# First full version of a gated cross-attention and FP8 feed-forward block, hand-synchronised across five engines

A Trainium2 kernel in raw Bass, reviewed for correctness before it was run.

## The reference

~~~python
import numpy as np
import jax
import jax.numpy as jnp
def _softmax(x, axis=-1):
    return jax.nn.softmax(x, axis=axis)
def _gelu(x):
    return jax.nn.gelu(x, approximate=True)
def _silu(x):
    return jax.nn.silu(x)
def _sigmoid(x):
    return jax.nn.sigmoid(x)
def _layernorm(x, axis=-1, eps=1e-05):
    m = jnp.mean(x, axis=axis, keepdims=True)
    v = jnp.var(x, axis=axis, keepdims=True)
    return (x - m) / jnp.sqrt(v + eps)
def _scatter_add(tgt, idx, src, axis=0):
    return tgt.at[idx].add(src)
def _segment_sum(src, seg, n):
    return jax.ops.segment_sum(src, seg, n)
kernel_name = 'mk_flamingo_gated_d1_seqx_r8_660eb1'
def setup_inputs(seed: int=0):
    np.random.seed(seed)
    _w = jnp.asarray
    def _rec_inputs():
        import jax
        import jax.numpy as jnp
        _rk = jax.random.key(seed)
        x = -0.000125 + 0.9999 * jax.random.normal(jax.random.fold_in(_rk, 1), (2, 256, 512), jnp.float32)
        _lenS = 256 - jax.random.randint(jax.random.fold_in(_rk, 7), (2,), 0, max(1, 256 // 4) + 1, jnp.int32)
        _lenS2 = 512 - jax.random.randint(jax.random.fold_in(_rk, 8), (2,), 0, max(1, 512 // 4) + 1, jnp.int32)
        _ctx_4096P = jax.random.normal(jax.random.fold_in(_rk, 11), (2, 16, 512), jnp.float32)
        _ctx_4096c = jax.random.dirichlet(jax.random.fold_in(_rk, 511), 0.3 * jnp.ones((16,), jnp.float32), (2, 512))
        _ctx_4096t = jnp.einsum('bsk,bkd->bsd', _ctx_4096c, _ctx_4096P)
        _ctx_4096t = _ctx_4096t * jax.lax.rsqrt(jnp.mean(jnp.square(_ctx_4096t)) + 1e-12) * 0.953939
        ctx_4096 = -5.72187e-05 + 0.999849 * (_ctx_4096t + 0.3 * jax.random.normal(jax.random.fold_in(_rk, 611), (2, 512, 512), jnp.float32))
        _g = jax.random.normal(jax.random.fold_in(_rk, 9001), (2, 1), jnp.float32)
        _g = jnp.sign(_g) * jnp.maximum(jnp.abs(_g), 1.0) + (_g == 0) * 1.0
        g_xattn = _g[0]
        g_ffn = _g[1]
        return (x, ctx_4096, g_xattn, g_ffn)
    x, ctx_4096, g_xattn, g_ffn = _rec_inputs()
    def _L0_xattn_setup():
        import jax, jax.numpy as jnp
        import numpy as np
        QMIN = 0.0
        QMAX = 255.0
        def fake_quant(x, scale, zp):
            s = scale.reshape(())
            z = zp.reshape(())
            q = jnp.clip(jnp.round(x / s + z), QMIN, QMAX)
            return (q - z) * s
        key = jax.random.key(seed)
        k1, k2 = jax.random.split(key)
        B, M, K, N = (4, 256, 512, 512)
        x1 = jax.random.normal(k1, (B, M, K), dtype=jnp.float32)
        x2 = jax.random.normal(k2, (B, K, N), dtype=jnp.float32)
        x1_scale = jnp.full((1,), 8.0 / 255.0, dtype=jnp.float32)
        x1_zp = jnp.full((1,), 128.0, dtype=jnp.float32)
        x2_scale = jnp.full((1,), 8.0 / 255.0, dtype=jnp.float32)
        x2_zp = jnp.full((1,), 128.0, dtype=jnp.float32)
        return {'x1': x1, 'x2': x2, 'x1_scale': x1_scale, 'x1_zp': x1_zp, 'x2_scale': x2_scale, 'x2_zp': x2_zp}
    _L0_xattn_all = _L0_xattn_setup()
    _L0_xattn_in = {k: v for k, v in _L0_xattn_all.items() if k in ('x1_scale', 'x1_zp', 'x2_scale', 'x2_zp')}
    del _L0_xattn_all
    def _L0_ffn_setup():
        import jax, jax.numpy as jnp
        import numpy as np
        FP8_MAX = 448.0
        CHUNK = 128
        def _quant_dequant_fp8(x):
            M, K = x.shape
            C = K // CHUNK
            xr = x.reshape(M, C, CHUNK)
            amax = jnp.max(jnp.abs(xr), axis=-1, keepdims=True)
            scale = jnp.maximum(amax, 0.0001) / FP8_MAX
            q = (xr / scale).astype(jnp.float8_e4m3fn)
            deq = q.astype(jnp.float32) * scale
            return deq.reshape(M, K)
        key = jax.random.key(seed)
        k0, k1, k2, k3, k4 = jax.random.split(key, 5)
        B, L, H, I = (2, 512, 512, 1792)
        X0 = jax.random.normal(k0, (B, L, H), dtype=jnp.float32)
        W0 = (jax.random.normal(k1, (I, H), dtype=jnp.float32) * 0.02).astype(jnp.bfloat16)
        bias0 = (jax.random.normal(k2, (I,), dtype=jnp.float32) * 0.02).astype(jnp.bfloat16)
        W1 = (jax.random.normal(k3, (H, I), dtype=jnp.float32) * 0.02).astype(jnp.bfloat16)
        bias1 = (jax.random.normal(k4, (H,), dtype=jnp.float32) * 0.02).astype(jnp.bfloat16)
        return {'X0': X0, 'W0': W0, 'bias0': bias0, 'W1': W1, 'bias1': bias1}
    _L0_ffn_all = _L0_ffn_setup()
    _L0_ffn_in = {k: v for k, v in _L0_ffn_all.items() if k in ('W0', 'bias0', 'W1', 'bias1')}
    del _L0_ffn_all
    return {'x': x, 'ctx_4096': ctx_4096, 'g_xattn': g_xattn, 'g_ffn': g_ffn, 'L0_xattn_x1_scale': _L0_xattn_in['x1_scale'], 'L0_xattn_x1_zp': _L0_xattn_in['x1_zp'], 'L0_xattn_x2_scale': _L0_xattn_in['x2_scale'], 'L0_xattn_x2_zp': _L0_xattn_in['x2_zp'], 'L0_ffn_W0': _L0_ffn_in['W0'], 'L0_ffn_bias0': _L0_ffn_in['bias0'], 'L0_ffn_W1': _L0_ffn_in['W1'], 'L0_ffn_bias1': _L0_ffn_in['bias1']}
def reference(x, ctx_4096, g_xattn, g_ffn, L0_xattn_x1_scale, L0_xattn_x1_zp, L0_xattn_x2_scale, L0_xattn_x2_zp, L0_ffn_W0, L0_ffn_bias0, L0_ffn_W1, L0_ffn_bias1):
    import jax
    import jax.numpy as jnp
    def _L0_xattn_ref(x1, x2, x1_scale, x1_zp, x2_scale, x2_zp):
        import jax, jax.numpy as jnp
        import numpy as np
        QMIN = 0.0
        QMAX = 255.0
        def fake_quant(x, scale, zp):
            s = scale.reshape(())
            z = zp.reshape(())
            q = jnp.clip(jnp.round(x / s + z), QMIN, QMAX)
            return (q - z) * s
        q1 = fake_quant(x1, x1_scale, x1_zp)
        q2 = fake_quant(x2, x2_scale, x2_zp)
        return jnp.matmul(q1, q2)
    def _L0_ffn_ref(X0, W0, bias0, W1, bias1):
        import jax, jax.numpy as jnp
        import numpy as np
        FP8_MAX = 448.0
        CHUNK = 128
        def _quant_dequant_fp8(x):
            M, K = x.shape
            C = K // CHUNK
            xr = x.reshape(M, C, CHUNK)
            amax = jnp.max(jnp.abs(xr), axis=-1, keepdims=True)
            scale = jnp.maximum(amax, 0.0001) / FP8_MAX
            q = (xr / scale).astype(jnp.float8_e4m3fn)
            deq = q.astype(jnp.float32) * scale
            return deq.reshape(M, K)
        B, L, H = X0.shape
        compute_dtype = W0.dtype
        X = X0.astype(compute_dtype).astype(jnp.float32).reshape(-1, H)
        W0d = _quant_dequant_fp8(W0.astype(jnp.float32))
        W1d = _quant_dequant_fp8(W1.astype(jnp.float32))
        Xd = _quant_dequant_fp8(X)
        D = Xd @ W0d.T + bias0.astype(jnp.float32)
        D = jax.nn.gelu(D, approximate=False)
        D = D.astype(compute_dtype).astype(jnp.float32)
        Dd = _quant_dequant_fp8(D)
        E = Dd @ W1d.T + bias1.astype(jnp.float32)
        return E.astype(compute_dtype).reshape(B, L, H)
    x = x + jnp.tanh(g_xattn[0]) * _L0_xattn_ref(_layernorm(x, axis=-1), ctx_4096, L0_xattn_x1_scale, L0_xattn_x1_zp, L0_xattn_x2_scale, L0_xattn_x2_zp)
    x = x + jnp.tanh(g_ffn[0]) * _L0_ffn_ref(_layernorm(x, axis=-1), L0_ffn_W0, L0_ffn_bias0, L0_ffn_W1, L0_ffn_bias1)
    return x
_drawn_inputs = setup_inputs
def setup_inputs(seed=0):
    import zlib
    import numpy as np
    out = dict(_drawn_inputs(seed))
    spreads = {}
    factors = {'L0_ffn_W0': 4.362, 'L0_ffn_bias0': 8.0, 'L0_ffn_W1': 4.159, 'L0_ffn_bias1': 48.32}
    for name, (base, spread) in spreads.items():
        noise = np.random.default_rng([zlib.crc32(name.encode()), seed]).standard_normal(out[name].shape)
        drawn = base * np.exp(spread * noise) if base else spread * noise
        out[name] = jnp.asarray(drawn.astype(out[name].dtype))
    for name, factor in factors.items():
        out[name] = (out[name] * factor).astype(out[name].dtype)
    return out
~~~

## The kernel

A first version; none has passed the check yet.

The kernel computes both gated residual stages in one launch. It layer-normalises x, quantises it and the context to 8-bit integers through U8 tiles, and multiplies them as exact fp32 integers. It then layer-normalises again and runs the two FFN matmuls on values rounded to the e4m3 grid. That rounding adds 1.5·2^E in bf16, and two matmuls against diag(amax), accumulated in the same bank, remove the offset, rescale and transpose. Three quantisation buffers, six diagonals and double-banked PSUM keep the engines overlapped.

~~~python
from contextlib import ExitStack
import concourse.bass as bass
from concourse import mybir
ALU = mybir.AluOpType
ACT = mybir.ActivationFunctionType
AX = mybir.AxisListType
F32 = mybir.dt.float32
F32R = mybir.dt.float32r
BF16 = mybir.dt.bfloat16
U16 = mybir.dt.uint16
U8 = mybir.dt.uint8
P = 128
FP8_MAX = 448.0
AMAX_FLOOR = 1e-4
LN_EPS = 1e-5
UNIT = 4
QBUFS = 3
DIAGS = 6
def widths(chunks):
    return [min(UNIT, chunks - c) for c in range(0, chunks, UNIT)]
def gated_ffn(nc, x, ctx_in, g_xattn, g_ffn, s1, z1, s2, z2, W0, bias0, W1, bias1, out):
    B, S, H = x.shape
    K = ctx_in.shape[1]
    I = W0.shape[0]
    TOK = B * S
    TT = TOK // P
    TB = S // P
    HC = H // P
    IC = I // P
    KC = K // P
    IG = widths(IC)
    assert K == H and KC == UNIT and HC == UNIT and IC % 2 == 0
    W0_ROWS = 2
    groups = ([("w0", n, [HC] * W0_ROWS) for n in range(IC // W0_ROWS)]
              + [("x", i, [HC]) for i in range(TT)]
              + [("w1", h, IG) for h in range(HC)]
              + [("d", i, IG) for i in range(TT)])
    first_unit = [0]
    for _, _, us in groups:
        first_unit.append(first_unit[-1] + len(us))
    UNITS_W0 = IC
    UNITS_X = UNITS_W0 + TT
    UNITS_W1 = UNITS_X + HC * len(IG)
    unit_chunks = [n for _, _, us in groups for n in us]
    unit_group = [g for g, (_, _, us) in enumerate(groups) for _ in us]
    W0_BEFORE_LN2 = 5
    with ExitStack() as ctx:
        def sb(name, shape, dt):
            return ctx.enter_context(nc.sbuf_tensor(name, shape, dt))
        def sem(name):
            return ctx.enter_context(nc.semaphore(name))
        xs = sb("xs", [P, TT, H], F32)
        cs = sb("cs", [P, B, KC, H], F32)
        w0s = sb("w0s", [P, IC, H], BF16)
        w1s = sb("w1s", [P, HC, I], BF16)
        b0s = sb("b0s", [1, I], BF16)
        b1s = sb("b1s", [1, H], BF16)
        prow = sb("prow", [1, 6], F32)
        ones = sb("ones", [1, P], F32)
        ident = sb("ident", [P, P], F32)
        scale_row = sb("scale_row", [1, P], BF16)
        pc = sb("pc", [P, 6], F32)
        S1, Z1, S2, Z2, GX, GF = [pc[:, n:n + 1] for n in range(6)]
        rs = sb("rs", [P, 2], F32)
        nz2 = sb("nz2", [P, 1], F32)
        th = sb("th", [P, 2], F32)
        att_gain = sb("att_gain", [P, 1], F32)
        ss12 = sb("ss12", [P, 1], F32)
        stats = sb("stats", [P, TT, nc.vector.BN_STATS_DIM], F32)
        mv = sb("mv", [P, TT, nc.vector.BN_AGGR_DIM], F32)
        ve = sb("ve", [P, TT], F32)
        sd = sb("sd", [P, TT], F32)
        r0 = sb("r0", [P, TT], F32)
        rr = sb("rr", [P, TT], F32)
        rstd = sb("rstd", [P, TT], F32)
        ln = sb("ln", [P, TT, H], F32)
        lq = sb("lq", [P, TT, H], U8)
        cq = sb("cq", [P, B, KC, H], U8)
        q1t = sb("q1t", [P, KC, TOK], F32)
        xb = sb("xb", [P, TT, H], BF16)
        QW = max(sum(us) for _, _, us in groups)
        am = sb("am", [P, QBUFS, QW], F32)
        amf = sb("amf", [P, QBUFS, QW], F32)
        qs = sb("qs", [P, QBUFS, QW], F32)
        qr = sb("qr", [P, QBUFS, QW], F32)
        qr16 = sb("qr16", [P, QBUFS, QW], F32)
        ax = sb("ax", [P, QW * P], BF16)
        fold = sb("fold", [P, QW * P // 2], BF16)
        mag = sb("mag", [P, QBUFS, QW * P], BF16)
        tt = sb("tt", [P, QBUFS, QW * P], BF16)
        diag = sb("diag", [P, DIAGS, UNIT, P], BF16)
        w0t = sb("w0t", [P, HC, I], F32R)
        xt = sb("xt", [P, HC, TOK], F32R)
        w1t = sb("w1t", [P, IC, H], F32R)
        dt_ = sb("dt_", [P, 2, IC, P], F32R)
        dact = w0s[:, :, :].rearrange("p t h -> p (t h)")[:, 0:TT * I].rearrange("p (i n) -> p i n", i=TT)
        assert TT * I <= IC * H
        eb = sb("eb", [P, 2, H], BF16)
        tbank = ctx.enter_context(nc.psum_tensor("tbank", [P, 2, 512], F32))
        abank = ctx.enter_context(nc.psum_tensor("abank", [P, 2, 512], F32))
        fbank = ctx.enter_context(nc.psum_tensor("fbank", [P, 2, 512], F32))
        ebank = ctx.enter_context(nc.psum_tensor("ebank", [P, 2, 512], F32))
        x_in = [sem(f"x_in{b}") for b in range(B)]
        ctx_in_sem = [sem(f"ctx_in{b}") for b in range(B)]
        w0_in = [sem(f"w0_in{n}") for n in range(IC // W0_ROWS)]
        w1_in = [sem(f"w1_in{h}") for h in range(HC)]
        bias_in = sem("bias_in")
        par_in = sem("par_in")
        const_ready = sem("const_ready")
        ident_step = sem("ident_step")
        par_bc = sem("par_bc")
        par_ready = sem("par_ready")
        tanh_ready = sem("tanh_ready")
        dve_step = sem("dve_step")
        act_step = sem("act_step")
        var_ready = sem("var_ready")
        sd_ready = sem("sd_ready")
        ln_ready = sem("ln_ready")
        cq_ready = sem("cq_ready")
        q1_tr = sem("q1_tr")
        q1_ready = sem("q1_ready")
        att_done = sem("att_done")
        x1_ready = sem("x1_ready")
        amax_ready = sem("amax_ready")
        t_ready = sem("t_ready")
        diag_ready = sem("diag_ready")
        tr_done = sem("tr_done")
        op_ready = sem("op_ready")
        f1_done = sem("f1_done")
        d_ready = sem("d_ready")
        f2_done = sem("f2_done")
        e_ready = sem("e_ready")
        res_ready = sem("res_ready")
        out_sem = sem("out_sem")
        x_d = x.rearrange("b (t p) h -> p (b t) h", p=P)
        ctx_d = ctx_in.rearrange("b (c p) n -> p b c n", p=P)
        w0_d = W0.rearrange("(t p) h -> p t h", p=P)
        w1_d = W1.rearrange("(t p) i -> p t i", p=P)
        out_d = out.rearrange("b (t p) h -> p (b t) h", p=P)
        block = ctx.enter_context(nc.Block())
        @block.sync
        def _(sp):
            for b in range(B):
                sp.dma_start(xs[:, b * TB:(b + 1) * TB, :], x_d[:, b * TB:(b + 1) * TB, :]).then_inc(x_in[b], 16)
            for n in range(IC // W0_ROWS):
                t = n * W0_ROWS
                sp.dma_start(w0s[:, t:t + W0_ROWS, :], w0_d[:, t:t + W0_ROWS, :]).then_inc(w0_in[n], 16)
                if n < B:
                    sp.dma_start(cs[:, n], ctx_d[:, n]).then_inc(ctx_in_sem[n], 16)
            for h in range(HC):
                sp.dma_start(w1s[:, h, :], w1_d[:, h, :]).then_inc(w1_in[h], 16)
            for i in range(TT):
                sp.wait_ge(res_ready, i + 1)
                sp.dma_start(out_d[:, i, :], xs[:, i, :]).then_inc(out_sem, 16)
            sp.wait_ge(out_sem, 16 * TT)
        @block.gpsimd
        def _(pool):
            for n, v in enumerate((s1, z1, s2, z2, g_xattn, g_ffn)):
                pool.dma_start(prow[:, n:n + 1], v.rearrange("(a n) -> a n", a=1)).then_inc(par_in, 16)
            pool.dma_start(b0s[:, :], bias0.rearrange("(a n) -> a n", a=1)).then_inc(bias_in, 16)
            pool.dma_start(b1s[:, :], bias1.rearrange("(a n) -> a n", a=1)).then_inc(bias_in, 16)
            pool.memset(ones[:, :], 1.0).then_inc(const_ready, 1)
            pool.memset(scale_row[:, :], FP8_MAX * FP8_MAX).then_inc(const_ready, 1)
            pool.memset(ident[:, :], 0.0).then_inc(ident_step, 1)
            pool.wait_ge(ident_step, 1)
            pool.affine_select(out=ident[:, :], in_=ident[:, :], compare_op=ALU.not_equal, fill=1.0, base=0,
                               pattern=[[-1, P]], channel_multiplier=1).then_inc(const_ready, 1)
            for u, n in enumerate(unit_chunks):
                g = unit_group[u]
                c = sum(unit_chunks[first_unit[g]:u])
                pool.wait_ge(amax_ready, g + 1)
                if u >= DIAGS:
                    pool.wait_ge(tr_done, u - DIAGS + 1)
                src = amf[:, g % QBUFS, c:c + n].unsqueeze(2).broadcast_to((P, n, P))
                pool.affine_select(out=diag[:, u % DIAGS, 0:n, :], in_=src, compare_op=ALU.is_equal, fill=0.0,
                                   base=0, pattern=[[0, n], [-1, P]], channel_multiplier=1).then_inc(diag_ready, 1)
        @block.vector
        def _(dve):
            steps = [0]
            def chain(ins):
                steps[0] += 1
                ins.then_inc(dve_step, 1)
                dve.wait_ge(dve_step, steps[0])
            def norm_stats(i, m):
                for j in range(i, i + m):
                    chain(dve.bn_stats(stats[:, j, :], xs[:, j, :]))
                for j in range(i, i + m):
                    chain(dve.bn_aggr(mv[:, j, :], stats[:, j, :]))
                chain(dve.tensor_scalar(ve[:, i:i + m], mv[:, i:i + m, 1], LN_EPS, None, ALU.add))
                dve.tensor_scalar(ve[:, i:i + m], ve[:, i:i + m], 1.0, None, ALU.mult).then_inc(var_ready, 1)
            def norm_rstd(i, m, n):
                dve.wait_ge(sd_ready, n)
                sl = slice(i, i + m)
                chain(dve.reciprocal(r0[:, sl], sd[:, sl]))
                chain(dve.tensor_tensor(rr[:, sl], r0[:, sl], r0[:, sl], ALU.mult))
                chain(dve.tensor_tensor(rr[:, sl], rr[:, sl], ve[:, sl], ALU.mult))
                chain(dve.tensor_scalar(rr[:, sl], rr[:, sl], -0.5, 1.5, ALU.mult, ALU.add))
                chain(dve.tensor_tensor(rstd[:, sl], r0[:, sl], rr[:, sl], ALU.mult))
            dve.wait_ge(par_bc, 1)
            chain(dve.tensor_copy(pc[:, :], ebank[:, 0, 0:6]))
            dve.tensor_scalar(nz2[:, :], Z2, -1.0, None, ALU.mult)
            dve.reciprocal(rs[:, 0:1], S1)
            dve.reciprocal(rs[:, 1:2], S2)
            chain(dve.tensor_tensor(ss12[:, :], S1, S2, ALU.mult))
            dve.tensor_scalar(ss12[:, :], ss12[:, :], 1.0, None, ALU.mult).then_inc(par_ready, 1)
            for b in range(B):
                dve.wait_ge(x_in[b], 16)
                norm_stats(b * TB, TB)
                norm_rstd(b * TB, TB, b + 1)
                for i in range(b * TB, (b + 1) * TB):
                    chain(dve.tensor_scalar(ln[:, i, :], xs[:, i, :], mv[:, i, 0:1], rstd[:, i:i + 1],
                                            ALU.subtract, ALU.mult))
                    chain(dve.tensor_scalar(lq[:, i, :], ln[:, i, :], rs[:, 0:1], Z1, ALU.mult, ALU.add))
                    dve.tensor_scalar(ln[:, i, :], lq[:, i, :], Z1, None, ALU.subtract).then_inc(ln_ready, 1)
            def quantise(g):
                kind, k, us = groups[g]
                n = sum(us)
                q = g % QBUFS
                if kind == "w0":
                    dve.wait_ge(w0_in[k], 16)
                    src = w0s[:, k * W0_ROWS:(k + 1) * W0_ROWS, :].rearrange("p t h -> p (t h)")
                elif kind == "x":
                    src = xb[:, k, :]
                elif kind == "w1":
                    dve.wait_ge(w1_in[k], 16)
                    src = w1s[:, k, :]
                else:
                    dve.wait_ge(d_ready, len(IG) * (k + 1))
                    src = dact[:, k, :]
                if g >= QBUFS:
                    dve.wait_ge(tr_done, first_unit[g - QBUFS + 1])
                    dve.wait_ge(diag_ready, first_unit[g - QBUFS + 1])
                chain(dve.tensor_scalar(ax[:, 0:n * P].bitcast(U16), src.bitcast(U16), 0x7FFF, None, ALU.bitwise_and))
                a3 = ax[:, 0:n * P].rearrange("p (c e) -> p c e", e=P)
                f3 = fold[:, 0:n * P // 2].rearrange("p (c e) -> p c e", e=P // 2)
                chain(dve.tensor_tensor(f3, a3[:, :, 0:P // 2], a3[:, :, P // 2:P], ALU.max))
                chain(dve.tensor_reduce(am[:, q, 0:n], f3, AX.X, ALU.max))
                dve.tensor_scalar(amf[:, q, 0:n], am[:, q, 0:n], AMAX_FLOOR, None, ALU.max).then_inc(amax_ready, 1)
                chain(dve.tensor_scalar(qs[:, q, 0:n], am[:, q, 0:n], AMAX_FLOOR, 1.0 / FP8_MAX, ALU.max, ALU.mult))
                chain(dve.reciprocal(qr[:, q, 0:n], qs[:, q, 0:n]))
                chain(dve.tensor_scalar(qr16[:, q, 0:n], qr[:, q, 0:n], 16.0, None, ALU.mult))
                for c in range(n):
                    last = dve.tensor_scalar(mag[:, q, c * P:(c + 1) * P], ax[:, c * P:(c + 1) * P],
                                             qr16[:, q, c:c + 1], 0.25, ALU.mult, ALU.max)
                chain(last)
                bits = mag[:, q, 0:n * P].bitcast(U16)
                chain(dve.tensor_scalar(bits, bits, 0x7F80, 0x8040, ALU.bitwise_and, ALU.bitwise_or))
                c = 0
                for w in us:
                    for _ in range(w):
                        last = dve.scalar_tensor_tensor(out=tt[:, q, c * P:(c + 1) * P], in0=src[:, c * P:(c + 1) * P],
                                                        scalar=qr[:, q, c:c + 1], in1=mag[:, q, c * P:(c + 1) * P],
                                                        op0=ALU.mult, op1=ALU.subtract)
                        c += 1
                    last.then_inc(t_ready, 1)
            g = 0
            while g < W0_BEFORE_LN2:
                quantise(g)
                g += 1
            dve.wait_ge(tanh_ready, 1)
            chain(dve.tensor_tensor(att_gain[:, :], th[:, 0:1], ss12[:, :], ALU.mult))
            for b in range(B):
                for i in range(b * TB, (b + 1) * TB):
                    dve.wait_ge(att_done, i + 1)
                    ins = dve.scalar_tensor_tensor(out=xs[:, i, :], in0=abank[:, i % 2, :], scalar=att_gain[:, 0:1],
                                                   in1=xs[:, i, :], op0=ALU.mult, op1=ALU.add)
                    ins.then_inc(x1_ready, 1)
                dve.wait_ge(x1_ready, (b + 1) * TB)
                norm_stats(b * TB, TB)
                norm_rstd(b * TB, TB, B + b + 1)
                for i in range(b * TB, (b + 1) * TB):
                    chain(dve.tensor_scalar(xb[:, i, :], xs[:, i, :], mv[:, i, 0:1], rstd[:, i:i + 1],
                                            ALU.subtract, ALU.mult))
            def finish(i):
                dve.wait_ge(e_ready, i + 1)
                dve.scalar_tensor_tensor(out=xs[:, i, :], in0=eb[:, i % 2, :], scalar=th[:, 1:2], in1=xs[:, i, :],
                                         op0=ALU.mult, op1=ALU.add).then_inc(res_ready, 1)
            while g < len(groups):
                quantise(g)
                if groups[g][0] == "d" and groups[g][1] >= 1:
                    finish(groups[g][1] - 1)
                g += 1
            finish(TT - 1)
        @block.scalar
        def _(act):
            steps = [0]
            act.wait_ge(par_ready, 1)
            act.activation(th[:, :], pc[:, 4:6], ACT.Tanh).then_inc(tanh_ready, 1)
            def root(b):
                act.wait_ge(var_ready, b + 1)
                sl = slice((b % B) * TB, (b % B + 1) * TB)
                act.activation(sd[:, sl], ve[:, sl], ACT.Sqrt).then_inc(sd_ready, 1)
            def quant_ctx(b):
                act.wait_ge(ctx_in_sem[b], 16)
                act.activation(cq[:, b], cs[:, b], ACT.Identity, scale=rs[:, 1:2], bias=Z2).then_inc(act_step, 1)
                act.wait_ge(act_step, b + 1)
                act.activation(cs[:, b], cq[:, b], ACT.Identity, bias=nz2[:, 0:1]).then_inc(cq_ready, 1)
            def move_q1(i):
                act.wait_ge(q1_tr, i + 1)
                act.activation(q1t[:, :, i * P:(i + 1) * P], tbank[:, i % 2, :].rearrange("p (c t) -> p c t", c=KC),
                               ACT.Copy).then_inc(q1_ready, 1)
            def move_unit(u):
                g = unit_group[u]
                kind, k, us = groups[g]
                w = unit_chunks[u]
                c = sum(unit_chunks[first_unit[g]:u])
                act.wait_ge(tr_done, u + 1)
                src = tbank[:, u % 2, 0:w * P].rearrange("p (c t) -> p c t", c=w)
                if kind == "w0":
                    row = k * W0_ROWS + (u - first_unit[g])
                    dst = w0t[:, :, row * P:(row + 1) * P]
                elif kind == "x":
                    dst = xt[:, :, k * P:(k + 1) * P]
                elif kind == "w1":
                    dst = w1t[:, c:c + w, k * P:(k + 1) * P]
                else:
                    if k >= 2:
                        act.wait_ge(f2_done, k - 1)
                    dst = dt_[:, k % 2, c:c + w, :]
                act.activation(dst, src, ACT.Copy).then_inc(op_ready, 1)
            def gelu(n):
                i, j = divmod(n, len(IG))
                c = sum(IG[:j])
                act.wait_ge(f1_done, n + 1)
                act.activation(dact[:, i, c * P:(c + IG[j]) * P], fbank[:, n % 2, 0:IG[j] * P], ACT.Gelu,
                               scale=1.0 / (FP8_MAX * FP8_MAX)).then_inc(d_ready, 1)
            def second(i):
                act.wait_ge(f2_done, i + 1)
                if i >= 2:
                    act.wait_ge(res_ready, i - 1)
                act.activation(eb[:, i % 2, :], ebank[:, i % 2, :], ACT.Copy,
                               scale=1.0 / (FP8_MAX * FP8_MAX)).then_inc(e_ready, 1)
            root(0)
            root(1)
            for i in range(TT):
                move_q1(i)
            for b in range(B):
                quant_ctx(b)
                move_unit(2 * b)
                move_unit(2 * b + 1)
            before = 2 * B
            for u in range(before, W0_BEFORE_LN2 * W0_ROWS):
                move_unit(u)
            root(2)
            root(3)
            for u in range(W0_BEFORE_LN2 * W0_ROWS, UNITS_X):
                move_unit(u)
            for n in range(TT * len(IG)):
                move_unit(UNITS_X + n)
                gelu(n)
            for i in range(TT):
                for j in range(len(IG)):
                    move_unit(UNITS_W1 + i * len(IG) + j)
                    if j == 0 and i >= 1:
                        second(i - 1)
            second(TT - 1)
        @block.tensor
        def _(pe):
            pe.wait_ge(par_in, 6 * 16)
            pe.wait_ge(const_ready, 3)
            pe.matmul(ebank[:, 0, 0:6], ones[:, :], prow[:, :], start=True, stop=True).then_inc(par_bc, 1)
            def turn_q1(i):
                pe.wait_ge(ln_ready, i + 1)
                if i >= 2:
                    pe.wait_ge(q1_ready, i - 1)
                for c in range(KC):
                    last = pe.transpose(tbank[:, i % 2, c * P:(c + 1) * P], ln[:, i, c * P:(c + 1) * P], ident[:, :])
                last.then_inc(q1_tr, 1)
            def attend(i):
                if i >= 2:
                    pe.wait_ge(x1_ready, i - 1)
                pe.wait_ge(q1_ready, i + 1)
                pe.wait_ge(cq_ready, i // TB + 1)
                for c in range(KC):
                    last = pe.matmul(abank[:, i % 2, :], q1t[:, c, i * P:(i + 1) * P], cs[:, i // TB, c, :],
                                     start=(c == 0), stop=(c == KC - 1))
                last.then_inc(att_done, 1)
            def turn_unit(u):
                g = unit_group[u]
                q = g % QBUFS
                c0 = sum(unit_chunks[first_unit[g]:u])
                pe.wait_ge(t_ready, u + 1)
                pe.wait_ge(diag_ready, u + 1)
                if u < 2:
                    pe.wait_ge(q1_ready, min(TT, u + 1 + TB))
                else:
                    pe.wait_ge(op_ready, u - 1)
                for c in range(unit_chunks[u]):
                    dst = tbank[:, u % 2, c * P:(c + 1) * P]
                    cols = slice((c0 + c) * P, (c0 + c + 1) * P)
                    pe.matmul(dst, tt[:, q, cols], diag[:, u % DIAGS, c, :], start=True, stop=False)
                    last = pe.matmul(dst, mag[:, q, cols], diag[:, u % DIAGS, c, :], start=False, stop=True)
                last.then_inc(tr_done, 1)
            def first(n):
                i, j = divmod(n, len(IG))
                c0, w = sum(IG[:j]), IG[j]
                if n >= 2:
                    pe.wait_ge(d_ready, n - 1)
                bank = fbank[:, n % 2, 0:w * P]
                pe.matmul(bank, scale_row[:, :], b0s[:, c0 * P:(c0 + w) * P], start=True, stop=False)
                for c in range(HC):
                    last = pe.matmul(bank, xt[:, c, i * P:(i + 1) * P], w0t[:, c, c0 * P:(c0 + w) * P],
                                     start=False, stop=(c == HC - 1))
                last.then_inc(f1_done, 1)
            def second(i, j):
                c0, w = sum(IG[:j]), IG[j]
                bank = ebank[:, i % 2, :]
                if j == 0:
                    if i >= 2:
                        pe.wait_ge(e_ready, i - 1)
                    pe.matmul(bank, scale_row[:, :], b1s[:, :], start=True, stop=False)
                pe.wait_ge(op_ready, UNITS_W1 + i * len(IG) + j + 1)
                for c in range(c0, c0 + w):
                    last = pe.matmul(bank, dt_[:, i % 2, c, :], w1t[:, c, :], start=False, stop=(c == IC - 1))
                if j == len(IG) - 1:
                    last.then_inc(f2_done, 1)
            for i in range(TT):
                turn_q1(i)
            turn_unit(0)
            turn_unit(1)
            attend(0)
            attend(1)
            turn_unit(2)
            turn_unit(3)
            for u in range(2 * B, W0_BEFORE_LN2 * W0_ROWS):
                if u < 2 * B + TB:
                    attend(TB + u - 2 * B)
                turn_unit(u)
            for u in range(W0_BEFORE_LN2 * W0_ROWS, UNITS_X):
                turn_unit(u)
            pe.wait_ge(bias_in, 2 * 16)
            pe.wait_ge(op_ready, UNITS_X)
            for n in range(TT * len(IG)):
                turn_unit(UNITS_X + n)
                first(n)
            pe.wait_ge(op_ready, UNITS_W1)
            for i in range(TT):
                for j in range(len(IG)):
                    turn_unit(UNITS_W1 + i * len(IG) + j)
                    if (i, j) != (0, 0):
                        second(*((i, j - 1) if j else (i - 1, len(IG) - 1)))
            second(TT - 1, len(IG) - 1)
_INS = ['x', 'ctx_4096', 'g_xattn', 'g_ffn', 'L0_xattn_x1_scale', 'L0_xattn_x1_zp', 'L0_xattn_x2_scale',
        'L0_xattn_x2_zp', 'L0_ffn_W0', 'L0_ffn_bias0', 'L0_ffn_W1', 'L0_ffn_bias1']
def kernel(**inputs):
    import numpy as _np
    import concourse.bacc as _bacc
    from concourse import mybir as _mybir
    from concourse.bass_utils import run_bass_kernel_spmd as _run
    nc = _bacc.Bacc("TRN2", target_bir_lowering=False, num_devices=1)
    arrays, args = {}, []
    for name in _INS:
        a = _np.ascontiguousarray(inputs[name])
        arrays[f"in_{name}"] = a
        args.append(nc.dram_tensor(f"in_{name}", a.shape, _mybir.dt.from_np(a.dtype), kind="ExternalInput").ap())
    o = nc.dram_tensor("out_0", inputs["x"].shape, _mybir.dt.float32, kind="ExternalOutput").ap()
    gated_ffn(nc, *args, o)
    r = _run(nc, [arrays], core_ids=[0])
    return r.results[0]["out_0"]
~~~

## The check

The check is the build for the chip, then a run in the instruction-level simulator with its race detector on. The run must end, and the outputs must be finite and agree with the reference within bounds. The ways it can end:

A. it passes
B. a data race: two accesses to the same memory (SBUF, PSUM or DRAM) that nothing orders, a PSUM bank conflict among them
C. a semaphore race: a wait that different increments can meet, or an increment or clear that is not ordered with a wait and can change what the wait sees
D. deadlock or hang: instructions wait on each other for ever, whether the build finds the cycle, the simulator stops, or the run times out
E. NaN or inf turns up in an output or on the way
F. wrong values: finite, but they differ from the reference by more than the check allows
G. a read of memory that was never written or still holds another tile's data, or an access out of bounds
H. the build refuses the kernel: no space, an operand or instruction that the hardware rules do not allow, or a check of the builder such as low-precision accumulation
I. the chip stops the program with an error

## The review, before the run

Sizes: TT=4, TB=2, HC=KC=4, IC=14, IG=[4,4,4,2]. The 19 groups hold 50 units: w0 0–13, x 14–17, w1 18–33, d 34–49.

**Space.** SBUF comes to about 202,200 bytes per partition, under the roughly 208 KiB the Trainium skill's SBUF page leaves usable. PSUM is four tensors of two banks, exactly eight banks. `TT * I` = 7168 = `IC * H`, so `dact` fits over `w0s`.

**dact over w0s.** `gelu(0)` waits on `f1_done`. PE reaches `first(0)` only after `pe.wait_ge(op_ready, UNITS_X)`, so all 14 w0 units were turned and DVE has finished reading `w0s`. Safe.

**tbank.** `turn_q1(i)` waits `q1_ready` i-1. Units 0 and 1 wait for 3 and 4 moved tiles. Later units wait `op_ready` u-1, so unit u-2 has left the bank. PE issues units 0 to 49 in order, so the counts are unambiguous.

**Other banks.** `abank` is held by `x1_ready` i-1, `fbank` by `d_ready` n-1 and `ebank` by `e_ready` i-1. Each is the count that frees tile n-2. Chunk groups within a tbank bank run one after another, so a later `start=True` clears no open sum.

**Quantiser buffers.** Group g waits `tr_done` and `diag_ready` at `first_unit[g-2]`, which covers every unit of group g-3. That protects `mag`, `tt` and `amf`. `diag[u % 6]` waits `tr_done` u-5. `ax` and `fold` are single, but every reader is chained or followed by a chained one.

**dt_ and eb.** Tile k≥2 waits `f2_done` k-1, and `second(i)` on ACT waits `res_ready` i-1. Both are right.

**Deadlock.** The tight place is `attend(2)`, which needs `x1_ready` 1. DVE gives that only after `quantise(4)`, which needs `tr_done` 4. Units 0–3 precede `attend(2)` in PE order, and ACT moves units 0 and 1 after `quant_ctx(0)`, so it clears. Next, `norm_rstd` needs `root(2)`, behind `move_unit(9)`. That needs `t_ready` 10, already given by five groups. At the tail, `finish(0)` follows `quantise(16)`. PE turns unit 38 from that group, runs `second(0,3)`, and ACT then runs `second(0)`. No cycle.

**Semaphores.** Each counter has one producing engine, or DMAs waited for in full: `par_in` 96, `bias_in` 32, `out_sem` 64. Input DMAs otherwise have their own semaphores.

**Same-engine hazards.** The skill's VectorE page says the drain does not make a read after write safe. Dependent DVE steps go through `chain` or a wait on another engine's reply. The extra multiplies by 1.0 on `ve` and `ss12` let one instruction carry the outgoing signal. ACT's `cq` read-back waits `act_step` b+1.

**Numerics.** For |v|=448, 16v=7168 gives E=12, and t stays within 5696–6592, where a bf16 ulp is 32, the e4m3 step. The 0.25 clamp gives a step of 2^-9, the subnormal step. If `mag` rounds up a binade, v is within 2^(e-8) of 2^(e+1) and lands there on either grid. t·amax is an exact 16-bit product, so adding mag·amax recovers q·amax exactly. 448² = 1.53125·2^17 is exact in bf16, so the bias rows scale correctly. Attention sums stay below 2^24. Layouts of `q1t`, `w0t`, `w1t` and `dt_` match their matmuls, and the chunks follow the reference's 128-wide axes.

**Least trust.** `lq` and `cq` rely on the U8 conversion both to round to nearest and to saturate. There is no explicit clip. A layer-norm value beyond ±4 leaves 0..255: about 16 of 262,144 normal samples, with context adding some. Wrapping would be an error near 8 in those elements, and truncation a half-step bias. No line of the kernel settles this, though it is the evident design. Second is the builder's view of `affine_select` from a broadcast fp32 source to bf16, the F32R outputs from ACT, and the positional `tensor_reduce` arguments.

Chances: A 0.62, B 0.05, C 0.02, D 0.03, E 0.01, F 0.13, G 0.02, H 0.11, I 0.01.

Forecast: A

## The result

The version passed the check.

## Why

No earlier run and no run with a part removed is shown. The explanation therefore comes from reading the code; the pass confirms only that the whole holds together. Every slip below is not run.

**Deadlock around `attend(2)`.** In PE order, `attend(2)` follows `turn_unit(3)` and precedes `turn_unit(4)`. It waits for `x1_ready` 1, which DVE gives only after `quantise(4)`. That call waits for `tr_done` at `first_unit[2]` = 4, and units 0 to 3 are already turned by then. With `W0_BEFORE_LN2 = 6`, `quantise(5)` would need `tr_done` 6. Units 4 and 5 stand behind `attend(2)`, so PE and DVE would wait on each other for ever.

**Deadlock at the tail.** `finish(0)` stands after `quantise(16)`, the group of the second `d` tile. It needs `e_ready` 1, hence PE's `second(0, 3)`, which follows `turn_unit(38)`. Unit 38 takes its `t_ready` 39 from `quantise(16)`. Calling `finish(0)` one group earlier would close a cycle.

**Quantiser slots.** `dve.wait_ge(tr_done, first_unit[g - QBUFS + 1])` counts every unit of group g-3, the last user of slot `g % QBUFS`. Indexing with `g - QBUFS` would make group 3 wait for 0 and overwrite `mag` and `tt` with nothing ordering PE's reads. The `diag_ready` wait beside it is already implied, because PE waits for each diagonal before raising `tr_done`.

**`dact` over `w0s`.** ACT writes the alias only after `f1_done`. PE reaches `first(0)` through `pe.wait_ge(op_ready, UNITS_X)`, so all 14 w0 units have been quantised, turned and moved.

**PSUM reuse.** In steady use each two-bank tensor is released by a count from the engine that empties it: `op_ready` u-1, `x1_ready` i-1, `d_ready` n-1 and `e_ready` i-1. The hand-over from the q1 transposes uses `min(TT, u + 1 + TB)`, which gives 3 and 4, the last q1 tile in each bank. A wait for 2 at unit 0 would let PE write bank 0 before tile 2 had been moved out.

**Same-engine dependencies.** `chain` puts a wait after each step passed to it. In the `mag` loop only the last chunk is waited for. The earlier chunks rest on the in-order Vector queue, and the race detector accepted that.

**FP8 rounding.** `mag` holds -1.5·2^E with E four binades above the value. Subtracting it puts the sum where the bf16 ulp equals the e4m3 step. The `0.25` clamp gives the subnormal step 2^-9. The second matmul into the same bank removes the offset, and, wherever the `AMAX_FLOOR` clamp does not act, `amax` is exact in the bf16 diagonal because it is the magnitude of a bf16 element. Without the factor 16 the offset would lie too low and the rounding would be too fine.

**Attention.** The operands are integers of magnitude at most 128, so a sum of 512 products stays within 2^23 and is exact in fp32.

**Not settled.** `lq` and `cq` have no clip or round instruction; the kernel leaves both to the U8 write. The pass shows the result is close enough. It does not show the conversion's exact rule, since the bounds are not printed and a few out-of-range elements or a half-step bias might fit inside them.

## On a chip

The U8 conversions behind `lq` and `cq` carry both the rounding and the clip, and nothing shown says that the chip converts as the simulator does. The ScalarE page of the Trainium skill says that Gelu, Tanh and Sqrt come from approximating tables. How closely the simulator follows those tables, or the chip's `float32r` products, is not shown either.

## The review in hindsight

The forecast was right, and the deadlock paragraph did most to decide it. It set `attend(2)` against `quantise(4)` and `finish(0)` against `quantise(16)` with actual unit numbers. Those are two places where moving one call by one group can hang the kernel. The slot arithmetic "covers every unit of group g-3" settled the reuse question in the same way.

One sentence is too broad: "Dependent DVE steps go through `chain` or a wait on another engine's reply." The `mag` chunks before the last, and the writes of `nz2` and `rs`, carry no increment of their own. They are covered by a wait on a later instruction of the same in-order engine. The conclusion stands, but that reliance should have been stated.

The U8 conversion was rightly named as deserving the least trust and left unproved. The pass does not prove it either. A truncating conversion's half-step bias might have stayed within bounds that are not printed.

## What to carry to other kernels

In a hand-synchronised kernel with several in-order engines, write down each engine's program order and check every wait against what its producer must finish first, using real indices. Software-pipelining offsets such as a prefetch depth or a delayed `finish` are where a single step can close a cycle. For rotating buffers, check that the wait counts every unit of the slot's previous user. Where a dtype conversion stands in for an explicit round or clip, treat a pass within tolerance as agreement, not as proof of the conversion rule.
